# A change to a kernel

A Trainium2 kernel in raw Bass. Each change is traced through the code before it is run; then its result is given, and at the end why.

## The inputs

The reference program's inputs, by name, type and shape:

~~~text
x: float32 [6250, 128]
src: int32 [100000]
dst: int32 [100000]
edge_attr_128: float32 [100000, 128]
edge_type_8: int32 [100000]
L0_gnn_W: float32 [128, 128]
L0_gnn_b: float32 [128]
L0_gnn_We: float32 [128, 128]
L0_gnn_be: float32 [128]
L1_gnn_q_w: float32 [128, 128]
L1_gnn_q_b: float32 [128]
L1_gnn_k_w: float32 [128, 128]
L1_gnn_v_w: float32 [128, 128]
L1_gnn_out_w: float32 [128, 128]
L1_gnn_out_b: float32 [128]
L1_gnn_g1: float32 [128]
L1_gnn_b1: float32 [128]
L1_gnn_lin1_w: float32 [512, 128]
L1_gnn_lin1_b: float32 [512]
L1_gnn_lin2_w: float32 [128, 512]
L1_gnn_lin2_b: float32 [128]
L1_gnn_g2: float32 [128]
L1_gnn_b2: float32 [128]
L2_gnn_W1: float32 [8, 128, 256]
L2_gnn_root1: float32 [128, 256]
L2_gnn_b1: float32 [256]
L2_gnn_W2: float32 [8, 256, 128]
L2_gnn_root2: float32 [256, 128]
L2_gnn_b2: float32 [128]
L3_gnn_Wq: float32 [128, 128]
L3_gnn_bq: float32 [128]
L3_gnn_Wk: float32 [128, 128]
L3_gnn_bk: float32 [128]
L3_gnn_Wv: float32 [128, 128]
L3_gnn_bv: float32 [128]
L3_gnn_Wskip: float32 [128, 128]
L3_gnn_bskip: float32 [128]
L3_gnn_Wgate: float32 [256, 128]
L3_gnn_Wfuse: float32 [128, 128]
~~~

## The kernel

This version passes the check below. Parts that the changes do not touch are left out, as marked.

~~~python
from contextlib import ExitStack
import concourse.bass as bass
from concourse import mybir
P = 128
D = 128
N = 6250
E = 100000
NW = 50
NP = NW * P
REST = N - (N // P) * P
LASTW = N // P
T = 832
TB = 7
TA = TB * P
# ... lines 15 to 17 left out
S = 16
NS = T // S
# ... lines 20 to 30 left out
class Chain:
    def __init__(self, eng, sem):
        self.eng, self.sem, self.n = eng, sem, 0
    def step(self, ins):
        ins.then_inc(self.sem, 1)
        self.n = self.n + 1
        self.eng.wait_ge(self.sem, self.n)
class Semaphores:
    def __init__(self, nc):
        self.nc, self.out = nc, []
# ... lines 41 to 47 left out
            def _(pool):
                nc.clear_and_free_semaphores(out)
        self.out = []
def windows_of(nc, g, engine, first, count=4, at=TA, top=NW - 1):
    _, values = nc.values_load_multi_w_load_instructions(
        g.rows[0:1, bass.ds(first + at, count)], engines=(engine,), min_val=0, max_val=top,
        skip_runtime_bounds_check_because="tile_tables clamps every entry to this range")
    return values
def window_of(nc, g, engine, k):
    _, values = nc.values_load_multi_w_load_instructions(
        g.rows[0:1, bass.ds(k + 2 * TA, 1)], engines=(engine,), min_val=0, max_val=NW - 1,
        skip_runtime_bounds_check_because="the survey ranks the windows 0 to NW - 1")
    return values[0]
# ... lines 61 to 64 left out
class Stage:
    def __init__(self, nc, name):
        self.nc, self.name, self.ctx = nc, name, ExitStack()
    def __enter__(self):
        return self
    def __exit__(self, *a):
        self.ctx.close()
    def sb(self, name, shape, dt=F32):
        return self.ctx.enter_context(self.nc.sbuf_tensor(f"{self.name}_{name}", shape, dt))
    def ps(self, name, shape=(P, 512), dt=F32):
        return self.ctx.enter_context(self.nc.psum_tensor(f"{self.name}_{name}", list(shape), dt))
# ... lines 76 to 83 left out
        dsti, part = st.sb("dsti", [EP, EC], I32), st.sb("part", [EP, EC], I32)
# ... lines 85 to 87 left out
        first = st.sb("first", [P, NW + 1])
# ... lines 89 to 99 left out
        pf, ps = st.ps("pf"), st.ps("ps")
        x_rest, x_in, pairs_in, dst_in, src_in, copied, padf = (
            sem("sv_" + k) for k in ("x_rest", "x_in", "pairs_in", "dst_in", "src_in", "copied", "padf"))
        dv, fell, flagged, counted, counts_in, totalled = (
            sem("sv_" + k) for k in ("dv", "fell", "flagged", "counted", "counts_in", "totalled"))
# ... lines 105 to 145 left out
            def _(pe):
                pe.wait_ge(fell, 1)
                nc.tensor.matmul(pf[0:1, 0:1], falls[:, :], g.ones[0:CP, 0:1], start=True, stop=True).then_inc(flagged, 1)
                pe.wait_ge(counted, 1)
                nc.tensor.matmul(ps[:, 0:NW + 1], g.ones[0:EP, :], below[:, :],
                                 start=True, stop=True).then_inc(counts_in, 1)
# ... lines 152 to 240 left out
def tables(nc, g, sem, a, early, scratch):
    W = 16
    GR = EC // W
    B8 = TB + 1
    K = NW // 5
    EVEN, LAY = 24, 30
    with Stage(nc, "od") as od:
        si, part = od.sb("si", [EP, EC], I32), od.sb("part", [EP, EC], I32)
# ... lines 249 to 259 left out
        less, var, rstd, shift = (st.sb(k, [P, NW]) for k in ("less", "var", "rstd", "shift"))
# ... lines 261 to 263 left out
        ps = st.ps("ps")
        pt = [st.ps("pt0"), st.ps("pt1")]
# ... lines 266 to 463 left out
    S = 4
# ... lines 465 to 467 left out
        part = st.sb("part", [EP, EC], I32)
        digit, mask, run, pos, ones = (st.sb(k, [EP, EC]) for k in ("digit", "mask", "run", "pos", "ones"))
        posi = st.sb("posi", [EP, EC], I32)
        count, total, base = (st.sb(k, [EP, P]) for k in ("count", "total", "base"))
        before = st.sb("before", [EP, EP])
        pay_s, idx_s = st.sb("pay_s", [EP, S, 4], I32), st.sb("idx_s", [EP, S], I32)
        frow = st.sb("frow", [EP, S, D])
        ps, pb = st.ps("ps"), st.ps("pb")
        pld, numbered, counted, mm, placed, staged, passed, out = (
            sem("so" + k) for k in ("_pld", "_numbered", "_counted", "_mm", "_placed", "_staged", "_passed", "_out"))
        sent = [[sem(f"so_sent{k}{s}") for s in range(S)] for k in range(2)]
# ... lines 479 to 593 left out
class Nodes:
    def __init__(self, nc, g, sem, st, name, weights, biases, transposed, scale, queries):
        self.nc, self.g, self.queries, self.scale = nc, g, queries, scale
        self.weights, self.biases, self.transposed = weights, biases, transposed
        self.w, self.bias = st.sb("w", [P, 3 * D]), st.sb("bias", [P, 3 * D])
# ... lines 599 to 610 stand in the diff
    def x_of(self, v):
        return self.g.x[:, bass.ds(v * D, D)]
    def query_of(self, v):
        return self.queries[:, bass.ds(v * D, D)]
    def load(self, sp):
        for k in range(3):
            sp.dma_start(self.w[:, k * D:(k + 1) * D], self.weights[k]).then_inc(self.ld, 16)
            if self.biases[k] is not None:
                sp.dma_start(self.bias[:, k * D:(k + 1) * D], self.biases[k].partition_broadcast(P)).then_inc(self.ld, 16)
    def prepare(self, dve):
# ... lines 621 to 623 left out
        for k in range(3):
            if self.biases[k] is None:
                nc.vector.memset(self.bias[:, k * D:(k + 1) * D], 0.0)
        dve.wait_ge(self.ld, 16 * self.loads)
        c.step(nc.vector.tensor_scalar(self.w[:, 2 * D:], self.w[:, 2 * D:], self.scale, None, ALU.mult))
        nc.vector.tensor_scalar(self.bias[:, 2 * D:], self.bias[:, 2 * D:], self.scale, None,
# ... lines 630 to 637 stand in the diff
        sp.dma_start(self.g.stash_d[:, bass.ds(v * D + NP, D)], self.hc[:, :]).then_inc(self.h_kept, 16)
    def store(self, sp, k):
        v = self.window(mybir.EngineType.SP, k)
        sp.wait_ge(self.biased, k + 1)
        sp.dma_start(self.g.pair_d[bass.ds(v * P, P), :], self.vk[:, :]).then_inc(self.stored, 16)
    def land(self, sp):
        for one in (self.x_kept, self.h_kept, self.stored):
            sp.wait_ge(one, 16 * NW)
    def stats(self, act, k):
        nc = self.nc
        v = self.window(mybir.EngineType.Activation, k)
        act.nop(nofuse=True)
# ... lines 650 to 654 left out
        act.nop(nofuse=True)
# ... lines 656 to 658 left out
        nc.scalar.activation(self.rstd[:, :], self.var[:, :], ACT.Sqrt, bias=self.eps[:, :],
                             scale=1.0 / D).then_inc(self.rooted, 1)
    def scales(self, dve, k):
        nc = self.nc
        dve.wait_ge(self.rooted, k + 1)
# ... lines 664 to 674 stand in the diff
    def turn(self, pe, k):
        pe.wait_ge(self.normed, k + 1)
        self.nc.tensor.transpose(self.pt[:, 0:D], self.hc[:, :], self.g.ident[:, :]).then_inc(self.turned, 1)
    def move(self, act, k):
        act.wait_ge(self.turned, k + 1)
        self.nc.scalar.copy(self.ht[:, :], self.pt[:, 0:D]).then_inc(self.moved, 1)
    def project(self, pe, k, first=False):
        pe.wait_ge(self.moved, k + 1)
# ... lines 683 to 687 left out
    def add_bias(self, dve, k, first=False):
# ... lines 689 to 696 left out
def gather_nodes(nc, g, sem, name, table, index, coef, weights, biases, scale, queries):
    R = 32
    G = 4
    B = 6
    V = 4
    with Stage(nc, name) as st:
        rows = st.sb("rows", [P, R, D])
        sel = st.sb("sel", [P, V, G, P])
        ps = [st.ps(f"ps{b}") for b in range(B)]
        nodes = Nodes(nc, g, sem, st, name, weights, biases, False, scale, queries)
        gathered = [sem(f"{name}_g{r}") for r in range(R // G)]
        sel_made, summed, added = sem(name + "_sel"), sem(name + "_summed"), sem(name + "_added")
        with nc.Block() as block:
            @block.gpsimd
            def _(pool):
                for t in range(MOST):
                    n = t // G
                    if t >= R and t % G == 0:
                        pool.wait_ge(summed, t - R + G)
                    pool.indirect_dma_start(rows[:, t % R, :], None, table, bass.IndirectOffsetOnAxis(index[:, t:t + 1], 0)) \
                        .then_inc(gathered[n % (R // G)], 16)
# ... lines 718 to 730 stand in the diff
            def _(act):
                act.wait_ge(nodes.ready, 1)
                for k in range(NW):
                    act.wait_ge(added, min(S * (k + 3) + 12, T))
# ... lines 735 to 758 left out
            def _(dve):
# ... lines 760 to 780 left out
                for n in range(T // G):
                    i, q = n // (S // G), n % (S // G)
                    if n + 2 < T // G:
                        make_sel(n + 2)
                    for s in range(G):
# ... lines 786 to 796 stand in the diff
    B = 4
    H = 8
    N1 = T // R
    W0 = 2 * D + RELS
    WARM = 6
    acc, table = g.acc0, g.node_d
    DVE_, ACT_, SP_ = mybir.EngineType.DVE, mybir.EngineType.Activation, mybir.EngineType.SP
    with Stage(nc, "l0e") as st:
        rows = st.sb("rows", [P, R, 2 * D])
# ... lines 806 to 811 left out
        deg, both, part, more, has = (st.sb("deg", [P, 1]), st.sb("both", [P, 2]), st.sb("part", [P, 2]), st.sb("more", [P, 1]),
                                      st.sb("has", [P, 1]))
# ... lines 814 to 817 left out
        rstd, shift = st.sb("rstd", [P, 1]), st.sb("shift", [P, 1])
        junk, hc, ht = st.sb("junk", [P, D]), st.sb("hc", [P, D]), st.sb("ht", [P, D])
        vk, prod = st.sb("vk", [P, 2 * D]), st.sb("prod", [P, D])
        ps = [st.ps(f"ps{b}") for b in range(B)]
# ... lines 822 to 836 left out
        def cols(v, n=D):
            return bass.ds(v * n, n)
        with nc.Block() as block:
            @block.gpsimd
            def _(pool):
                for t in range(T):
                    if t >= R and t % G == 0:
                        pool.wait_ge(summed, t - R + G)
                    pool.indirect_dma_start(rows[:, t % R, 0:D], None, table,
                                            bass.IndirectOffsetOnAxis(g.src_i[:, t:t + 1], 0)).then_inc(gathered[t % R], 16)
            @block.sync
            def _(sp):
                def keep_x(k):
                    if here(k):
                        v = window_of(nc, g, SP_, k)
                        sp.wait_ge(x_done, k + 1)
                        sp.dma_start(g.stash_d[:, cols(v)], g.x[:, cols(v)]).then_inc(x_kept, 16)
# ... lines 854 to 858 left out
                def store(k):
                    if here(k):
                        v = window_of(nc, g, SP_, k)
                        sp.wait_ge(halved, k + 1)
                        sp.dma_start(g.pair_d[bass.ds(v * P, P), :], vk[:, :]).then_inc(stored, 16)
# ... lines 864 to 940 left out
                def move(k):
                    act.wait_ge(turned, k + 1)
                    reach(act, projected, k)
                    reach(act, ht_kept, 16 * k)
                    nc.scalar.copy(ht[:, :], ph[:, 0:D]).then_inc(moved, 1)
# ... lines 946 to 998 left out
                def turn(k):
                    pe.wait_ge(normed, k + 1)
                    reach(pe, moved, k)
                    nc.tensor.transpose(ph[:, 0:D], hc[:, :], g.ident[:, :]).then_inc(turned, 1)
# ... lines 1003 to 1037 left out
                def add(t, s, w):
                    dve.wait_ge(summed, t + 1)
                    reach(dve, added, t)
                    one = acc[:, bass.ds(w * W0, W0)]
                    nc.vector.tensor_tensor(one, one, ps[s][:, 0:W0], ALU.add).then_inc(added, 1)
# ... lines 1043 to 1148 left out
def after_first(nc, g, sem):
    W0 = 2 * D + RELS
    acc3 = g.acc0[:, :].rearrange("p (w f) -> p w f", f=W0)
    with Stage(nc, "l0b") as st:
        pc = st.ps("pc")
        dv, restored, lined = (sem("l0b_" + k) for k in ("dv", "restored", "lined"))
        with nc.Block() as block:
            @block.tensor
            def _(pe):
                pe.wait_ge(restored, 1)
                nc.tensor.matmul(pc[:, 0:NS], g.ones[0:1, :], g.dloc[0:1, 0:T:S], start=True, stop=True).then_inc(lined, 1)
            @block.vector
            def _(dve):
                c = Chain(dve, dv)
                late = slice((TB - 1) * P, TB * P)
                nc.vector.tensor_copy(g.dloc[:, late], g.late[:, 0, :]).then_inc(restored, 1)
                nc.vector.tensor_reduce(g.deg[:, :], acc3[:, :, 2 * D:], X, ALU.add)
                nc.vector.tensor_copy(g.src_i[:, late], g.late_src[:, :])
                c.step(nc.vector.tensor_copy(g.rel[:, late], g.late[:, 1, :]))
                nc.vector.tensor_copy(g.count[:, :].rearrange("p (w f) -> p w f", f=RELS), acc3[:, :, 2 * D:])
                nc.vector.scalar_tensor_tensor(g.msg_i[:, :], g.src_i[:, :], float(RELS), g.rel[:, :], ALU.mult, ALU.add)
# ... lines 1170 to 1176 stand in the diff
    R = 48
# ... lines 1178 to 1184 stand in the diff
        wide = st.sb("wide", [P, 2, S, P])
        sel = st.sb("sel", [P, V, G, P])
        ve = st.sb("ve", [P, V, G, aw])
# ... lines 1188 to 1191 left out
        both = st.sb("both", [P, 2 * P])
# ... lines 1193 to 1197 left out
        join = st.sb("join", [P, 2, P])
        top = st.sb("top", [P, P])
# ... lines 1200 to 1209 left out
        ps = [st.ps(f"ps{b}") for b in range(3)]
        px = pb[:, 2 * P:4 * P].rearrange("p (k s h) -> p k s h", k=2, h=HS)
# ... lines 1212 to 1223 left out
        with nc.Block() as block:
            @block.gpsimd
            def _(pool):
                for t in range(MOST):
# ... lines 1228 to 1230 left out
                    pool.indirect_dma_start(rows[:, t % R, :], None, g.pair_d,
# ... lines 1232 to 1239 stand in the diff
                        .then_inc(local_in[b], 16)
                    if s >= 2:
                        sp.wait_ge(fell, s - 1)
                        if first:
                            sp.wait_ge(firsts, s - 1)
                    sp.dma_start(mask[:, b, :, :].rearrange("p k e -> p (k e)"), g.mask_d[s * P:(s + 1) * P, :]) \
# ... lines 1246 to 1251 stand in the diff
                def look_up(n):
                    if n % GS == 0:
                        held["ws"] = windows_of(nc, g, mybir.EngineType.PE, n * G, S)
                    ws = held["ws"][n % GS * G:n % GS * G + G]
# ... lines 1256 to 1295 left out
                def sum_up(t):
# ... lines 1297 to 1301 left out
                    if t >= 6 and t % 2 == 0:
                        pe.wait_ge(added, t - 4)
# ... lines 1304 to 1309 stand in the diff
                    b = s - 1
                    here = 0 <= b < NS
                    if here:
# ... lines 1313 to 1318 stand in the diff
                    if here:
                        hand_back(b)
                    if s < NS:
# ... lines 1322 to 1324 left out
                        turn_weights(b)
# ... lines 1326 to 1331 stand in the diff
                    if s < NS:
                        turn_scores(s)
# ... lines 1334 to 1339 stand in the diff
                    act.wait_ge(selt_made, s + 1)
                    if s >= 2:
                        act.wait_ge(looked, GS * (s - 1))
                    nc.scalar.copy(wide[:, s % 2, :, :], selt[:, s % 2, :, :]).then_inc(widened, 1)
# ... lines 1344 to 1363 left out
                def put_beside(n):
# ... lines 1365 to 1369 left out
                    if first:
                        ins = nc.scalar.copy(ve[:, n % V, :, D:].rearrange("p i (k h) -> p i k h", k=2),
                                             weights[:, b % 2, :, k:k + G, :].rearrange("p k i h -> p i k h"))
                    else:
                        ins = nc.scalar.copy(ve[:, n % V, :, D:], weights[:, b % 2, 0, k:k + G, 0:heads])
                    ins.then_inc(beside, 1)
                act.wait_ge(set_up, 1)
# ... lines 1377 to 1388 stand in the diff
                def make_selt(s):
# ... lines 1390 to 1508 left out
                def add(t):
# ... lines 1510 to 1514 left out
                    if t % S == 0:
                        dve.wait_ge(scaled, 2 * (t // S) + 2)
                    if t >= 1:
                        dve.wait_ge(added, t)
                    part = acc[:, bass.ds(w * aw, aw)]
                    nc.vector.tensor_tensor(part, part, slot(t), ALU.add).then_inc(added, 1)
                nc.vector.memset(over[:, 0:1], FAR)
                nc.vector.memset(back[:, :], FAR)
                nc.vector.memset(scores[:, :, :], 0.0)
# ... lines 1524 to 1532 stand in the diff
                        scan_forward(b)
                    if has_z:
                        add(S * z + 8)
                    if has_b:
# ... lines 1537 to 1547 stand in the diff
                        add(S * z + 10)
                    if has_a:
# ... lines 1550 to 1555 stand in the diff
                    if has_a:
# ... lines 1557 to 1561 left out
                    if has_b:
# ... lines 1563 to 1568 stand in the diff
                    if has_a:
# ... lines 1570 to 1591 left out
                    if has_b:
                        add(S * b + 1)
                        weigh(GS * b + 2)
                        add(S * b + 2)
# ... lines 1596 to 1601 stand in the diff
    K = FF // P
    G = 4
    NG = -(-NW // G)
    PARTS = [0, 4, 16, 28, 40, NW]
# ... lines 1606 to 1610 left out
            acc = sacc.sb("acc", [P, NW * AW])
# ... lines 1612 to 1618 left out
                top, mx, den = (sd.sb(k, [P, NW, H]) for k in ("top", "mx", "den"))
# ... lines 1620 to 1643 left out
                def cols(k):
                    lo, hi = of_group(k)
                    return slice(lo * D, hi * D), (hi - lo) * D
# ... lines 1647 to 1724 left out
                        def mix(k):
                            pe.wait_ge(moved, k + 1)
                            if k >= 2:
                                pe.wait_ge(taken, k - 1)
                            nc.tensor.matmul(po[k % 2][:, 0:cols(k)[1]], ow[:, :], zt[:, k % 2, 0:cols(k)[1]],
                                             start=True, stop=True).then_inc(mixed, 1)
# ... lines 1731 to 1874 left out
def gather_relations(nc, g, sem, name, table, index, width, acc, a):
    R = 16
    G = 4
    B = 5
    LAG = 3
    K3 = 3 * RELS
    with Stage(nc, name) as st:
        rows = st.sb("rows", [P, R, width])
# ... lines 1883 to 1888 left out
        ps = [st.ps(f"ps{b}") for b in range(B)]
        pn = st.ps("pn")
        pt, pm = st.ps("pt"), st.ps("pm")
        pr = pt[:, HID:HID + D]
        w, root, bias = st.sb("w", [P, 2, RELS, D]), st.sb("root", [P, 2, D]), st.sb("bias", [P, D])
        hc, ht = st.sb("hc", [P, HID]), st.sb("ht", [P, 2, HID])
# ... lines 1895 to 1897 left out
        dv, split, selt_made, counted, marked, weighed, coef_made, sel_made, summed, added = (
            sem(f"{name}_{k}") for k in ("dv", "split", "selt", "counted", "marked", "weighed", "coef", "sel", "summed",
                                         "added"))
        ld, picked, turned, moved, rooted, mult, taken, biased, rtaken = (
            sem(f"{name}_{k}") for k in ("ld", "picked", "turned", "moved", "rooted", "mult", "taken", "biased", "rtaken"))
        stored = [sem(f"{name}_stored{b}") for b in range(2)]
        with nc.Block() as block:
            @block.gpsimd
            def _(pool):
                for t in range(MOST):
                    if t >= R and t % G == 0:
                        pool.wait_ge(summed, t - R + G)
                    pool.indirect_dma_start(rows[:, t % R, :], None, table,
                                            bass.IndirectOffsetOnAxis(index[:, t:t + 1], 0)).then_inc(gathered[t % R], 16)
            @block.sync
            def _(sp):
                def store(k):
                    v = window_of(nc, g, mybir.EngineType.SP, k)
                    sp.wait_ge(taken, 2 * k + 2)
                    sp.dma_start(g.msg2_d[bass.ds(v * P, P), :], msg[:, k % 2, :]).then_inc(stored[k % 2], 16)
# ... lines 1918 to 2040 left out
                def add(t, w):
                    dve.wait_ge(summed, t + 1)
                    if t >= 1:
                        dve.wait_ge(added, t)
                    part = acc[:, bass.ds(w * width, width)]
                    nc.vector.tensor_tensor(part, part, ps[t % B][:, 0:width], ALU.add).then_inc(added, 1)
# ... lines 2047 to 2099 left out
def layer2(nc, g, sem, a):
    with Stage(nc, "l2") as st:
        acc = st.sb("acc", [P, NW * HID])
        with Stage(nc, "l2a") as s1:
            W = 5
            K = NW // W
            x3 = g.x[:, :].rearrange("p (w f) -> p w f", f=D)
            w, root, bias = s1.sb("w", [P, RELS, HID]), s1.sb("root", [P, HID]), s1.sb("bias", [P, HID])
            ht = s1.sb("ht", [P, 2, D])
# ... lines 2109 to 2147 left out
                    def move(v):
                        act.wait_ge(turned, v + 1)
                        if v >= 2:
                            act.wait_ge(mult, 4 * (v - 1))
                        nc.scalar.copy(ht[:, v % 2, :], pt[v % 2][:, 0:D]).then_inc(moved, 1)
# ... lines 2153 to 2176 left out
                    def turn(v):
                        pe.wait_ge(normed, v + 1)
                        if v >= 2:
                            pe.wait_ge(moved, v - 1)
                        nc.tensor.transpose(pt[v % 2][:, 0:D], g.h[:, v * D:(v + 1) * D], g.ident[:, :]).then_inc(turned, 1)
# ... lines 2182 to 2235 left out
def layer3(nc, g, sem, a, out):
    H = 2
    AW = D + H
    with Stage(nc, "l3") as st:
        acc = st.sb("acc", [P, NW * AW])
        with Stage(nc, "l3t") as tables:
            queries = tables.sb("queries", [P, NP])
            gather_nodes(nc, g, sem, "l2f", g.msg2_d.rearrange("n (r f) -> (n r) f", r=RELS), g.msg_i, g.coef,
# ... lines 2244 to 2399 stand in the diff
    with ExitStack() as ctx:
        sem = Semaphores(nc)
        def sb(name, shape, dt=F32):
            return ctx.enter_context(nc.sbuf_tensor(name, shape, dt))
# ... lines 2404 to 2406 left out
        g.ident, g.ones = sb("ident", [P, P]), sb("ones", [P, P])
        g.xh = sb("xh", [P, 2 * NP])
# ... lines 2409 to 2415 left out
        g.rows = sb("rows", [1, 2 * TA + P], I32)
        g.deg = sb("deg", [P, NW])
        g.count = sb("count", [P, NW * RELS])
        g.rows_d = nc.dram_tensor("rows_d", (1, 2 * TA + P), I32, kind="Internal").ap()
        g.keys_d = nc.dram_tensor("keys_d", (P + T * P + P,), F32, kind="Internal").ap()
        g.node_d = nc.dram_tensor("node_d", (NP, D), F32, kind="Internal").ap()
        g.pair_d = nc.dram_tensor("pair_d", (NP, 2 * D), F32, kind="Internal").ap()
        g.stash_d = nc.dram_tensor("stash_d", (P, 2 * NP), F32, kind="Internal").ap()
# ... lines 2424 to 2439 left out
        first = middle.enter_context(Stage(nc, "l1t"))
        queries, own = first.sb("queries", [P, NP]), first.sb("own", [P, NW * 8])
# ... lines 2442 to 2474 left out
~~~

## The check

Each version is built for the chip and then run in the instruction-level simulator with its race detector on. The run must end, and the outputs must be finite and agree with the reference within bounds. A version can fail by a data race, a semaphore race, a deadlock, NaN or inf, wrong values, a read of memory that it has not written, or a refusal by the build. The simulator fills memory that was never written with NaN and refuses most reads of bytes that still belong to an earlier tile.

## Change 1, to the kernel above

~~~diff
--- before.py
+++ after.py
@@ -599,12 +599,12 @@
         self.total, self.less, self.var = st.sb("total", [P, 1]), st.sb("less", [P, 1]), st.sb("var", [P, 1])
         self.rstd, self.shift, self.eps = st.sb("rstd", [P, 1]), st.sb("shift", [P, 1]), st.sb("eps", [P, 1])
         self.junk, self.hc, self.ht = st.sb("junk", [P, D]), st.sb("hc", [P, D]), st.sb("ht", [P, D])
-        self.vk = st.sb("vk", [P, 2 * D])
+        self.vk, self.both = st.sb("vk", [P, 2 * D]), st.sb("both", [P, D])
         self.pt, self.po = st.ps("pt"), st.ps("po")
         (self.ld, self.ready, self.squared, self.rooted, self.scaled, self.normed, self.turned, self.moved, self.projected,
-         self.biased, self.queried, self.stored, self.h_kept, self.x_kept, self.dv) = (
+         self.biased, self.queried, self.stored, self.h_kept, self.x_kept, self.joined, self.dv) = (
             sem(f"{name}_{k}") for k in ("ld", "ready", "squared", "rooted", "scaled", "normed", "turned", "moved",
-                                         "projected", "biased", "queried", "stored", "h_kept", "x_kept", "ndv"))
+                                         "projected", "biased", "queried", "stored", "h_kept", "x_kept", "joined", "ndv"))
         self.loads = 3 + sum(b is not None for b in biases)
     def window(self, engine, k):
         return window_of(self.nc, self.g, engine, k)
@@ -630,8 +630,8 @@
                                 ALU.mult).then_inc(self.ready, 1)
     def keep_x(self, sp, k):
         v = self.window(mybir.EngineType.SP, k)
-        sp.wait_ge(self.rooted, k + 1)
-        sp.dma_start(self.g.stash_d[:, bass.ds(v * D, D)], self.x_of(v)).then_inc(self.x_kept, 16)
+        sp.wait_ge(self.joined, k + 1)
+        sp.dma_start(self.g.stash_d[:, bass.ds(v * D, D)], self.both[:, :]).then_inc(self.x_kept, 16)
     def keep_h(self, sp, k):
         v = self.window(mybir.EngineType.SP, k)
         sp.wait_ge(self.normed, k + 1)
@@ -664,11 +664,18 @@
         nc.vector.reciprocal(self.rstd[:, :], self.rstd[:, :]).then_inc(self.scaled, 1)
         dve.wait_ge(self.scaled, 2 * k + 1)
         nc.vector.tensor_tensor(self.shift[:, :], self.less[:, :], self.rstd[:, :], ALU.mult).then_inc(self.scaled, 1)
+    def join(self, dve, k, first=False):
+        v = self.window(mybir.EngineType.DVE, k)
+        dve.wait_ge(self.normed, k + 1)
+        if not first:
+            dve.wait_ge(self.x_kept, 16 * k)
+        self.nc.vector.tensor_tensor(self.both[:, :], self.x_of(v), self.hc[:, :], ALU.add).then_inc(self.joined, 1)
     def norm(self, act, k, first=False):
         v = self.window(mybir.EngineType.Activation, k)
         act.wait_ge(self.scaled, 2 * k + 2)
         if not first:
             act.wait_ge(self.h_kept, 16 * k)
+            act.wait_ge(self.joined, k)
         act.nop(nofuse=True)
         self.nc.scalar.activation(self.hc[:, :], self.x_of(v), ACT.Relu, bias=self.shift[:, :],
                                   scale=self.rstd[:, :]).then_inc(self.normed, 1)
@@ -718,13 +725,11 @@
             @block.sync
             def _(sp):
                 nodes.load(sp)
-                nodes.keep_x(sp, 0)
                 for k in range(NW):
                     nodes.keep_h(sp, k)
+                    nodes.keep_x(sp, k)
                     if k >= 1:
                         nodes.store(sp, k - 1)
-                    if k + 1 < NW:
-                        nodes.keep_x(sp, k + 1)
                 nodes.store(sp, NW - 1)
                 nodes.land(sp)
             @block.scalar
@@ -786,11 +791,14 @@
                         add(n * G + s)
                     if q == 1 and i >= 4:
                         nodes.scales(dve, i - 4)
+                    if q == 2 and i >= 4:
+                        nodes.join(dve, i - 4, first=i == 4)
                     if q == 3 and i >= 4:
                         nodes.add_bias(dve, i - 4, first=i == 4)
                 for k in range(NS - 4, NW):
                     nodes.scales(dve, k)
-                    nodes.add_bias(dve, k, first=False)
+                    nodes.join(dve, k)
+                    nodes.add_bias(dve, k)
 def gather_first(nc, g, sem, a, queries, own):
     R = 16
     G = 4
@@ -1170,7 +1178,135 @@
                 dve.wait_ge(lined, 1)
                 nc.vector.tensor_scalar(g.lead[:, :], pc[:, 0:NS], g.tile_f[:, 0:1], None, ALU.is_equal)
                 nc.vector.tensor_scalar(g.rest[:, :], pc[:, 0:NS], g.tile_f[:, 0:1], None, ALU.not_equal)
-def attention_edges(nc, g, sem, name, heads, queries, first, acc, aw):
+class Outputs:
+    H = 2
+    AW = D + H
+    EACH = NW + 2
+    def __init__(self, nc, g, sem, st, a, out, acc):
+        self.nc, self.g, self.a, self.out, self.acc = nc, g, a, out, acc
+        self.wskip, self.wg, self.wf = st.sb("wskip", [P, D]), st.sb("wg", [P, D]), st.sb("wf", [P, 2, D])
+        self.bs, self.den = st.sb("bs", [P, 1]), st.sb("den", [P, self.H])
+        self.both, self.h = st.sb("o_both", [P, 2, D]), st.sb("o_h", [P, 2, D])
+        self.z, self.ht, self.xt = st.sb("o_z", [P, D]), st.sb("o_ht", [P, D]), st.sb("o_xt", [P, D])
+        self.gates, self.diff = st.sb("o_gates", [P, 2, D]), st.sb("o_diff", [P, 2, D])
+        self.res = st.sb("o_res", [P, 2, D])
+        self.po = st.ps("o_po")
+        (self.ld, self.halved, self.clamped, self.capped, self.shared, self.evened, self.turned, self.moved, self.mixed,
+         self.biased, self.gated, self.acted, self.apart, self.weighed, self.done, self.sent) = (
+            sem(f"l3o_{k}") for k in ("ld", "halved", "clamped", "capped", "shared", "evened", "turned", "moved", "mixed",
+                                      "biased", "gated", "acted", "apart", "weighed", "done", "sent"))
+        self.landed = [sem(f"l3o_landed{b}") for b in range(2)]
+    def window(self, engine, k):
+        return window_of(self.nc, self.g, engine, k) if k < NW else LASTW - 1 + k - NW
+    def cols(self, v, at=0):
+        return bass.ds(v * D + at, D) if not isinstance(v, int) else slice(v * D + at, v * D + at + D)
+    def load(self, sp):
+        a, sent = self.a, self.ld
+        sp.dma_start(self.wskip[:, :], a["L3_gnn_Wskip"]).then_inc(sent, 16)
+        sp.dma_start(self.wg[:, :], a["L3_gnn_Wgate"][0:P, :]).then_inc(sent, 16)
+        sp.dma_start(self.wf[:, 0, :], a["L3_gnn_Wgate"][P:2 * P, :]).then_inc(sent, 16)
+        sp.dma_start(self.wf[:, 1, :], a["L3_gnn_Wfuse"]).then_inc(sent, 16)
+        sp.dma_start(self.bs[:, :], a["L3_gnn_bskip"].rearrange("(p o) -> p o", o=1)).then_inc(sent, 16)
+    def fetch(self, sp, k):
+        v = self.window(mybir.EngineType.SP, k)
+        if k >= 2:
+            sp.wait_ge(self.done, k - 1)
+        sp.dma_start(self.h[:, k % 2, :], self.g.stash_d[:, self.cols(v, NP)]).then_inc(self.landed[k % 2], 16)
+        sp.dma_start(self.both[:, k % 2, :], self.g.stash_d[:, self.cols(v)]).then_inc(self.landed[k % 2], 16)
+    def store(self, sp, k):
+        if k == 0:
+            sp.wait_ge(self.clamped, 1)
+        if k < NW:
+            v = windows_of(self.nc, self.g, mybir.EngineType.SP, k + P // 2, count=1, at=2 * TA, top=LASTW - 1)[0]
+            sp.wait_ge(self.done, k + 1)
+            sp.dma_start(self.out[bass.ds(v * P, P), :], self.res[:, k % 2, :]).then_inc(self.sent, 16)
+            return
+        if k == NW:
+            sp.wait_ge(self.sent, 16 * NW)
+        v = LASTW - 1 + k - NW
+        rows = min(P, N - v * P)
+        sp.wait_ge(self.done, k + 1)
+        sp.dma_start(self.out[v * P:v * P + rows, :], self.res[0:rows, k % 2, :]).then_inc(self.sent, 16)
+    def land(self, sp):
+        sp.wait_ge(self.sent, 16 * self.EACH)
+    def share(self, act, k):
+        nc = self.nc
+        v = self.window(mybir.EngineType.Activation, k)
+        act.wait_ge(self.shared, k + 1)
+        if k >= 1:
+            act.wait_ge(self.mixed, k)
+        for h in range(self.H):
+            at = h * (D // self.H)
+            act.nop(nofuse=True)
+            ins = nc.scalar.activation(self.z[:, at:at + D // self.H], self.acc[:, self.part(v, at, D // self.H)],
+                                       ACT.Copy, scale=self.den[:, h:h + 1])
+        ins.then_inc(self.evened, 1)
+    def part(self, v, at, n):
+        return bass.ds(v * self.AW + at, n) if not isinstance(v, int) else slice(v * self.AW + at, v * self.AW + at + n)
+    def move(self, act, k):
+        act.wait_ge(self.turned, k + 1)
+        if k >= 1:
+            act.wait_ge(self.gated, k)
+        self.nc.scalar.copy(self.ht[:, :], self.po[:, 0:D]).then_inc(self.moved, 1)
+    def shift(self, act, k):
+        act.wait_ge(self.mixed, k + 1)
+        self.nc.scalar.activation(self.xt[:, :], self.po[:, 0:D], ACT.Identity, bias=self.bs[:, 0:1]).then_inc(self.biased, 1)
+    def squash(self, act, k):
+        act.wait_ge(self.gated, k + 1)
+        if k >= 1:
+            act.wait_ge(self.weighed, k)
+        self.nc.scalar.activation(self.gates[:, :, :].rearrange("p k f -> p (k f)"), self.po[:, 0:2 * D],
+                                  ACT.Tanh).then_inc(self.acted, 1)
+    def turn(self, pe, k):
+        pe.wait_ge(self.landed[k % 2], 32 * (k // 2 + 1))
+        if k >= 1:
+            pe.wait_ge(self.acted, k)
+        self.nc.tensor.transpose(self.po[:, 0:D], self.h[:, k % 2, :], self.g.ident[:, :]).then_inc(self.turned, 1)
+    def mix(self, pe, k):
+        pe.wait_ge(self.moved, k + 1)
+        pe.wait_ge(self.evened, k + 1)
+        self.nc.tensor.matmul(self.po[:, 0:D], self.wskip[:, :], self.ht[:, :], start=True, stop=False)
+        self.nc.tensor.matmul(self.po[:, 0:D], self.z[:, :], self.g.ident[:, :], start=False, stop=True).then_inc(self.mixed, 1)
+    def gate(self, pe, k):
+        pe.wait_ge(self.biased, k + 1)
+        self.nc.tensor.matmul(self.po[:, 0:2 * D], self.xt[:, :], self.wf[:, :, :].rearrange("p k f -> p (k f)"),
+                              start=True, stop=False)
+        self.nc.tensor.matmul(self.po[:, 0:D], self.ht[:, :], self.wg[:, :], start=False, stop=True).then_inc(self.gated, 1)
+    def prepare(self, dve):
+        nc, g = self.nc, self.g
+        at = 2 * TA
+        nc.vector.tensor_scalar(g.rows[0:1, at + P // 2:at + P // 2 + NW], g.rows[0:1, at:at + NW], LASTW - 1, None,
+                                ALU.min).then_inc(self.clamped, 1)
+        dve.wait_ge(self.ld, 80)
+        nc.vector.tensor_scalar(self.wg[:, :], self.wg[:, :], 0.5, None, ALU.mult).then_inc(self.halved, 1)
+        nc.vector.tensor_scalar(self.wf[:, 0, :], self.wf[:, 0, :], 0.5, None, ALU.mult).then_inc(self.halved, 1)
+    def cap(self, dve, k):
+        v = self.window(mybir.EngineType.DVE, k)
+        if k >= 1:
+            dve.wait_ge(self.evened, k)
+        self.nc.vector.tensor_scalar(self.den[:, :], self.acc[:, self.part(v, D, self.H)], 0.5, None,
+                                     ALU.max).then_inc(self.capped, 1)
+    def invert(self, dve, k):
+        dve.wait_ge(self.capped, k + 1)
+        self.nc.vector.reciprocal(self.den[:, :], self.den[:, :]).then_inc(self.shared, 1)
+    def take_apart(self, dve, k):
+        dve.wait_ge(self.acted, k + 1)
+        self.nc.vector.tensor_tensor(self.diff[:, 0, :], self.gates[:, 1, :], self.h[:, k % 2, :],
+                                     ALU.subtract).then_inc(self.apart, 1)
+    def weigh(self, dve, k):
+        dve.wait_ge(self.apart, k + 1)
+        if k >= 1:
+            dve.wait_ge(self.done, k)
+        self.nc.vector.scalar_tensor_tensor(self.diff[:, 1, :], self.gates[:, 0, :], 1.0, self.diff[:, 0, :],
+                                            ALU.add, ALU.mult).then_inc(self.weighed, 1)
+    def finish(self, dve, k):
+        dve.wait_ge(self.weighed, k + 1)
+        dve.wait_ge(self.landed[k % 2], 32 * (k // 2 + 1))
+        if k >= 2:
+            dve.wait_ge(self.sent, 16 * (k - 1))
+        self.nc.vector.scalar_tensor_tensor(self.res[:, k % 2, :], self.diff[:, 1, :], 0.5, self.both[:, k % 2, :],
+                                            ALU.mult, ALU.add).then_inc(self.done, 1)
+def attention_edges(nc, g, sem, name, heads, queries, first, acc, aw, outputs=None):
     HD = D // heads
     G = 4
     GS = S // G
@@ -1178,7 +1314,10 @@
     RG = R // G
     V = 4
     own = 2 * heads if first else heads
+    late = outputs is not None
+    LAG = 5
     with Stage(nc, name) as st:
+        o = outputs(st) if late else None
         rows = g.xh[:, 0:R * 2 * D].rearrange("p (r f) -> p r f", f=2 * D)
         local = st.sb("local", [P, 2, S * P], BF16)
         selt = st.sb("selt", [P, 2, S, P], BF16)
@@ -1232,8 +1371,15 @@
                                             bass.IndirectOffsetOnAxis(g.src_i[:, t:t + 1], 0)).then_inc(gathered[n % RG], 16)
             @block.sync
             def _(sp):
+                if late:
+                    o.load(sp)
+                    o.fetch(sp, 0)
+                    o.fetch(sp, 1)
                 for s in range(NS):
                     b = s % 2
+                    if late and s >= LAG + 2:
+                        o.store(sp, s - LAG - 2)
+                        o.fetch(sp, s - LAG)
                     if s >= 2:
                         sp.wait_ge(selt_made, s - 1)
                     sp.dma_start(local[:, b, :], g.local_d[s * S * P:(s + 1) * S * P].partition_broadcast(P)) \
@@ -1246,6 +1392,12 @@
                         .then_inc(mask_in[b], 16)
                     sp.dma_start(ends[:, b, :, :], view(g.ends_d.tensor, s * S, [[0, HS], [TA, 2], [1, S]])) \
                         .then_inc(mask_in[b], 16)
+                if late:
+                    for k in range(NS - LAG - 2, o.EACH):
+                        o.store(sp, k)
+                        if k + 2 < o.EACH:
+                            o.fetch(sp, k + 2)
+                    o.land(sp)
             @block.tensor
             def _(pe):
                 held = {}
@@ -1304,6 +1456,8 @@
                     nc.tensor.matmul(slot(t), sel[:, n % V, t % G, :], ve[:, n % V, t % G, :],
                                      start=True, stop=True).then_inc(summed, 1)
                 pe.wait_ge(set_up, 1)
+                if late:
+                    pe.wait_ge(o.halved, 2)
                 look_up(0)
                 look_up(1)
                 for s in range(NS + 2):
@@ -1313,6 +1467,8 @@
                         summarise(b)
                     if s < NS:
                         look_up(GS * s + 2)
+                    if late and s >= LAG:
+                        o.turn(pe, s - LAG)
                     if b >= 1:
                         sum_up(S * (b - 1) + 14)
                         sum_up(S * (b - 1) + 15)
@@ -1326,6 +1482,8 @@
                     if s < NS - 1:
                         look_up(GS * s + 4)
                         look_up(GS * s + 5)
+                    if late and s >= LAG:
+                        o.mix(pe, s - LAG)
                     if here:
                         for k in range(4):
                             sum_up(S * b + k)
@@ -1334,6 +1492,13 @@
                     if here:
                         for k in range(4, 14):
                             sum_up(S * b + k)
+                    if late and s >= LAG:
+                        o.gate(pe, s - LAG)
+                if late:
+                    for k in range(NS + 2 - LAG, o.EACH):
+                        o.turn(pe, k)
+                        o.mix(pe, k)
+                        o.gate(pe, k)
             @block.scalar
             def _(act):
                 def widen(s):
@@ -1377,12 +1542,27 @@
                 widen(0)
                 widen(1)
                 for b in range(NS):
+                    k = b + 1 - LAG
+                    if late and k >= 1:
+                        o.squash(act, k - 1)
                     if b + 2 < NS:
                         widen(b + 2)
+                    if late and k >= 0:
+                        o.share(act, k)
+                        o.move(act, k)
                     exps(b)
                     take_weights(b)
                     for j in range(GS):
                         put_beside(GS * b + j)
+                    if late and k >= 0:
+                        o.shift(act, k)
+                if late:
+                    o.squash(act, NS - LAG)
+                    for k in range(NS + 1 - LAG, o.EACH):
+                        o.share(act, k)
+                        o.move(act, k)
+                        o.shift(act, k)
+                        o.squash(act, k)
             @block.vector
             def _(dve):
                 windows = {}
@@ -1524,9 +1704,14 @@
                 nc.vector.memset(diag[:, :], 0.0)
                 nc.vector.memset(acc[:, :], 0.0).then_inc(set_up, 1)
                 make_selt(0)
+                if late:
+                    o.prepare(dve)
                 for s in range(NS + 2):
                     b, z = s - 1, s - 2
                     has_a, has_b, has_z = s < NS, 0 <= b < NS, z >= 0
+                    if late and s >= LAG:
+                        dve.wait_ge(added, S * (s - 2) + 8)
+                        o.cap(dve, s - LAG)
                     if has_a:
                         product(GS * s)
                     if has_b:
@@ -1537,11 +1722,15 @@
                         scan_back(b)
                     if has_z:
                         add(S * z + 9)
+                    if late and s >= LAG:
+                        o.invert(dve, s - LAG)
                     if has_a:
                         reduce(GS * s)
                     if has_b:
                         spread_ends(b)
                         make_sel(GS * b)
+                    if late and s >= LAG + 1:
+                        o.take_apart(dve, s - LAG - 1)
                     if s + 1 < NS:
                         make_selt(s + 1)
                     if has_z:
@@ -1550,6 +1739,8 @@
                         product(GS * s + 1)
                     if has_z:
                         add(S * z + 11)
+                    if late and s >= LAG + 1:
+                        o.weigh(dve, s - LAG - 1)
                     if has_b:
                         scan_carries(b)
                         make_sel(GS * b + 1)
@@ -1563,6 +1754,8 @@
                         pick(b)
                     if has_z:
                         add(S * z + 13)
+                    if late and s >= LAG + 1:
+                        o.finish(dve, s - LAG - 1)
                     if has_b:
                         pick_sum(b)
                         make_sel(GS * b + 2)
@@ -1596,6 +1789,15 @@
                         weigh(GS * b + 3)
                         for k in range(3, 8):
                             add(S * b + k)
+                if late:
+                    dve.wait_ge(added, T)
+                    for k in range(NS + 1 - LAG, o.EACH):
+                        if k >= NS + 2 - LAG:
+                            o.cap(dve, k)
+                            o.invert(dve, k)
+                        o.take_apart(dve, k)
+                        o.weigh(dve, k)
+                        o.finish(dve, k)
 def layer1(nc, g, sem, a, queries, own):
     H = 8
     AW = D + 2 * H
@@ -2244,156 +2446,8 @@
                          [a["L3_gnn_Wv"], a["L3_gnn_Wk"], a["L3_gnn_Wq"]],
                          [a["L3_gnn_bv"], a["L3_gnn_bk"], a["L3_gnn_bq"]], 64.0 ** -0.5, queries)
             sem.give_back()
-            attention_edges(nc, g, sem, "l3te", H, queries, False, acc, AW)
-        acc3 = acc[:, :].rearrange("p (w f) -> p w f", f=AW)
-        with Stage(nc, "l3o") as so:
-            W = 10
-            K = NW // W
-            den = so.sb("den", [P, NW, H])
-            wskip, wg, wf = so.sb("wskip", [P, D]), so.sb("wg", [P, D]), so.sb("wf", [P, 2, D])
-            bs = so.sb("bs", [P, 1])
-            ht, xt = so.sb("ht", [P, 4, D]), so.sb("xt", [P, 3, D])
-            gates = so.sb("gates", [P, 3, 2, D])
-            diff = so.sb("diff", [P, 3, 2, D])
-            pt = [so.ps(f"pt{b}") for b in range(2)]
-            px = [so.ps(f"px{b}") for b in range(3)]
-            pg = [so.ps(f"pg{b}") for b in range(3)]
-            ld, dv, halved, scaled, turned, moved, mixed, biased, gated, acted, apart, weighed, joined, summed, sent = (
-                sem("l3o_" + k) for k in ("ld", "dv", "halved", "scaled", "turned", "moved", "mixed", "biased", "gated",
-                                          "acted", "apart", "weighed", "joined", "summed", "sent"))
-            h_in = [sem(f"l3o_h_in{k}") for k in range(K)]
-            x_in = [sem(f"l3o_x_in{k}") for k in range(K)]
-            with nc.Block() as block:
-                @block.sync
-                def _(sp):
-                    def fetch(k, start, landed):
-                        cols = slice(start + k * W * D, start + (k + 1) * W * D)
-                        sp.dma_start(g.xh[:, cols], g.stash_d[:, cols]).then_inc(landed, 16)
-                    fetch(0, NP, h_in[0])
-                    sp.dma_start(wskip[:, :], a["L3_gnn_Wskip"]).then_inc(ld, 16)
-                    sp.dma_start(wg[:, :], a["L3_gnn_Wgate"][0:P, :]).then_inc(ld, 16)
-                    sp.dma_start(wf[:, 0, :], a["L3_gnn_Wgate"][P:2 * P, :]).then_inc(ld, 16)
-                    sp.dma_start(wf[:, 1, :], a["L3_gnn_Wfuse"]).then_inc(ld, 16)
-                    sp.dma_start(bs[:, :], a["L3_gnn_bskip"].rearrange("(p o) -> p o", o=1)).then_inc(ld, 16)
-                    fetch(0, 0, x_in[0])
-                    for k in range(1, K):
-                        fetch(k, NP, h_in[k])
-                        fetch(k, 0, x_in[k])
-                    for k in range(K):
-                        v0, v1 = k * W, min((k + 1) * W, LASTW)
-                        sp.wait_ge(summed, (k + 1) * W)
-                        sp.dma_start(out[v0 * P:v1 * P, :].rearrange("(w p) f -> p w f", p=P),
-                                     g.x[:, v0 * D:v1 * D].rearrange("p (w f) -> p w f", f=D)).then_inc(sent, 16)
-                    sp.dma_start(out[LASTW * P:N, :], g.x[0:REST, LASTW * D:(LASTW + 1) * D]).then_inc(sent, 16)
-                    sp.wait_ge(sent, 16 * (K + 1))
-                @block.gpsimd
-                def _(pool):
-                    for k in range(K):
-                        cols = slice(k * W * D, (k + 1) * W * D)
-                        pool.wait_ge(h_in[k], 16)
-                        pool.wait_ge(x_in[k], 16)
-                        nc.gpsimd.tensor_tensor(g.x[:, cols], g.x[:, cols], g.h[:, cols], ALU.add).then_inc(joined, 1)
-                @block.scalar
-                def _(act):
-                    def move(v):
-                        act.wait_ge(turned, v + 1)
-                        if v >= 4:
-                            act.wait_ge(gated, v - 3)
-                        nc.scalar.copy(ht[:, v % 4, :], pt[v % 2][:, 0:D]).then_inc(moved, 1)
-                    def shift(v):
-                        act.wait_ge(mixed, v + 1)
-                        if v >= 3:
-                            act.wait_ge(gated, v - 2)
-                        nc.scalar.activation(xt[:, v % 3, :], px[v % 3][:, 0:D], ACT.Identity,
-                                             bias=bs[:, 0:1]).then_inc(biased, 1)
-                    def squash(v):
-                        act.wait_ge(gated, v + 1)
-                        if v >= 3:
-                            act.wait_ge(weighed, v - 2)
-                        nc.scalar.activation(gates[:, v % 3, :, :].rearrange("p k f -> p (k f)"), pg[v % 3][:, 0:2 * D],
-                                             ACT.Tanh).then_inc(acted, 1)
-                    act.wait_ge(ld, 80)
-                    move(0)
-                    move(1)
-                    shift(0)
-                    for v in range(NW):
-                        if v + 2 < NW:
-                            move(v + 2)
-                        if v + 1 < NW:
-                            shift(v + 1)
-                        squash(v)
-                @block.tensor
-                def _(pe):
-                    def turn(v):
-                        if v % W == 0:
-                            pe.wait_ge(h_in[v // W], 16)
-                        if v >= 2:
-                            pe.wait_ge(moved, v - 1)
-                        nc.tensor.transpose(pt[v % 2][:, 0:D], g.h[:, v * D:(v + 1) * D], g.ident[:, :]).then_inc(turned, 1)
-                    def mix(v):
-                        pe.wait_ge(moved, v + 1)
-                        if v % W == 0:
-                            pe.wait_ge(scaled, v // W + 1)
-                        if v >= 3:
-                            pe.wait_ge(biased, v - 2)
-                        nc.tensor.matmul(px[v % 3][:, 0:D], wskip[:, :], ht[:, v % 4, :], start=True, stop=False)
-                        nc.tensor.matmul(px[v % 3][:, 0:D], acc3[:, v, 0:D], g.ident[:, :],
-                                         start=False, stop=True).then_inc(mixed, 1)
-                    def gate(v):
-                        pe.wait_ge(biased, v + 1)
-                        if v >= 3:
-                            pe.wait_ge(acted, v - 2)
-                        nc.tensor.matmul(pg[v % 3][:, 0:2 * D], xt[:, v % 3, :], wf[:, :, :].rearrange("p k f -> p (k f)"),
-                                         start=True, stop=False)
-                        nc.tensor.matmul(pg[v % 3][:, 0:D], ht[:, v % 4, :], wg[:, :], start=False, stop=True) \
-                            .then_inc(gated, 1)
-                    pe.wait_ge(halved, 1)
-                    turn(0)
-                    turn(1)
-                    mix(0)
-                    for v in range(NW):
-                        if v + 2 < NW:
-                            turn(v + 2)
-                        if v + 1 < NW:
-                            mix(v + 1)
-                        gate(v)
-                @block.vector
-                def _(dve):
-                    c = Chain(dve, dv)
-                    c.step(nc.vector.tensor_scalar(den[:, :, :], acc3[:, :, D:], 0.5, None, ALU.max))
-                    c.step(nc.vector.reciprocal(den[:, :, :], den[:, :, :]))
-                    for k in range(K):
-                        ws = slice(k * W, (k + 1) * W)
-                        zk = acc3[:, ws, 0:D].rearrange("p w (h d) -> p w h d", h=H)
-                        nc.vector.tensor_tensor(zk, zk, den[:, ws, :].unsqueeze(3).broadcast_to([P, W, H, 64]),
-                                                ALU.mult).then_inc(scaled, 1)
-                        if k == 0:
-                            dve.wait_ge(ld, 80)
-                            nc.vector.tensor_scalar(wg[:, :], wg[:, :], 0.5, None, ALU.mult)
-                            c.step(nc.vector.tensor_scalar(wf[:, 0, :], wf[:, 0, :], 0.5, None, ALU.mult))
-                            nc.vector.engine_nop().then_inc(halved, 1)
-                    def part(v):
-                        dve.wait_ge(acted, v + 1)
-                        if v >= 3:
-                            dve.wait_ge(summed, v - 2)
-                        nc.vector.tensor_tensor(diff[:, v % 3, 0, :], gates[:, v % 3, 1, :], g.h[:, v * D:(v + 1) * D],
-                                                ALU.subtract).then_inc(apart, 1)
-                    def weigh(v):
-                        dve.wait_ge(apart, v + 1)
-                        nc.vector.scalar_tensor_tensor(diff[:, v % 3, 1, :], gates[:, v % 3, 0, :], 1.0, diff[:, v % 3, 0, :],
-                                                       ALU.add, ALU.mult).then_inc(weighed, 1)
-                    def add(v):
-                        xv = g.x[:, v * D:(v + 1) * D]
-                        if v % W == 0:
-                            dve.wait_ge(joined, v // W + 1)
-                        dve.wait_ge(weighed, v + 1)
-                        nc.vector.scalar_tensor_tensor(xv, diff[:, v % 3, 1, :], 0.5, xv, ALU.mult, ALU.add).then_inc(summed, 1)
-                    part(0)
-                    for v in range(NW):
-                        weigh(v)
-                        if v + 1 < NW:
-                            part(v + 1)
-                        add(v)
+            attention_edges(nc, g, sem, "l3te", H, queries, False, acc, AW,
+                            lambda st: Outputs(nc, g, sem, st, a, out, acc))
 class Held:
     pass
 def gnn_stack(nc, a, out):
~~~

### Trace

1. Hunks in order.
- Nodes.__init__: adds the SBUF tile `both` [P, D] and the semaphore `joined`.
- keep_x: now waits `joined` and stores `both`, no longer x.
- join: new DVE add. norm: gains a wait on `joined`.
- gather_nodes: SP now issues keep_h(k), keep_x(k), store(k-1). DVE calls join at q == 2 and in the tail.
- Outputs: new class with tiles, one PSUM bank `o_po`, sixteen semaphores and `landed[2]`. It writes g.rows at 2*TA+64.
- attention_edges: `outputs` argument and LAG = 5, with output steps woven into the SP, PE, ACT and DVE loops, plus tails.
- layer3: the stage l3o is removed, including its Pool join, the `h_in`/`x_in` fetches and the final stores.

2. Node part. Is `both` safe? join(k) waits `self.normed, k + 1`, and for k >= 1 it waits `self.x_kept, 16 * k`. keep_x(k-1) is the last DMA issued on that semaphore, so 16k is its full count. hc is rewritten by norm(k) only after `act.wait_ge(self.joined, k)`. The reads of x and hc are therefore protected.

3. Can the new SP order in gather_nodes stall? For k = 0, keep_h waits normed 1 and keep_x waits joined 1. For k = 1, keep_h waits normed 2, keep_x waits joined 2, and store(0) waits biased 1. DVE has scales(0) in i = 4 at q = 1, join(0) at q = 2 and add_bias(0) at q = 3. norm(1) needs h_kept 16 and joined 1, both produced earlier. join(1) needs x_kept 16, issued on SP once joined reached 1. In the tail, k = 48 and 49 follow scales, join, add_bias. No cycle appears in the printed lines.

4. Outputs setup. `load` issues five DMAs on ld, 80 in all, and `prepare` waits 80. `halved` receives 2 and PE waits 2. g.rows has length 2*TA+128. The clamped entries occupy offsets 64 to 113 of the last 128, while the ranks occupy 0 to 49, so they are disjoint and in bounds. SP waits `clamped` before its first read of them.

5. Bank `o_po`. turn(k) waits acted k, move waits turned, mix waits moved and evened, shift waits mixed, gate waits biased, and squash waits gated. Each use follows the previous reader. In gate the first matmul has start=True over 0:2D, and the second adds on 0:D with start=False, so it accumulates as the Trainium skill's PSUM page describes. The total bank count depends on left-out lines.

6. Trip counts. PE turns 0..48 in the loop and 49..51 in the tail. ACT shares 0..47 in the loop and squashes 0..46, then squash(47) and 48..51. DVE caps 0..48 and finishes 0..47 in the loop, then caps 49..51 and finishes 48..51. SP stores 0..44 and fetches 0..46, then stores 45..51 and fetches 47..51. All four streams cover 52.

7. Relative order of PE, ACT and DVE for k = 0. DVE s = 5 does cap(0), then invert(0). PE s = 5 does turn(0), mix(0) and gate(0). ACT b = 4 does share(0), move(0) and shift(0), and b = 5 opens with squash(0). DVE s = 6 does take_apart(0), which needs acted 1. ACT b = 5 reaches squash(0) after gate(0) at PE s = 5. Whether scan_forward(4), ahead of invert(0), needs exps(4) lies in left-out lines; nothing printed shows a cycle there.

8. SP against DVE. SP iteration s begins, for s >= 7, with
`o.store(sp, s - LAG - 2)` and `o.fetch(sp, s - LAG)`,
and only then issues `sp.dma_start(local[:, b, :], g.local_d[s * S * P:...])`. At s = 7 this is store(0), which executes `sp.wait_ge(self.clamped, 1)` and then `sp.wait_ge(self.done, k + 1)`, that is done >= 1. local for s = 7 is behind that wait.

9. Who raises done to 1? finish(0), called by DVE under `if late and s >= LAG + 1: o.finish(dve, s - LAG - 1)`, hence at DVE s = 6. The printed order within DVE iteration 6 is: cap(1), product, scans, invert(1), reduce, make_sel, take_apart(0), `if s + 1 < NS: make_selt(s + 1)`, product, add, weigh(0), scan_carries, and later finish(0). So make_selt(7) stands before finish(0) in the DVE's program order.

10. Does make_selt(7) need local block 7? Its body is left out. The indexing is fixed by what surrounds it: SP reuses slot s % 2 of `local` after `sp.wait_ge(selt_made, s - 1)`, that is after make_selt(0..s-2), so make_selt(s-2) is the reader of block s-2. ACT takes `selt[:, s % 2]` after selt_made s+1. make_selt(0) runs before the loop and make_selt(s+1) inside it. Thus make_selt(7) builds from block 7 in slot 1. Its arrival is the fourth DMA on local_in[1] (s = 1, 3, 5, 7), count 64, and only 48 has been issued.

11. Could SP have issued block 7 ahead? The loop issues exactly one local DMA per iteration, and the prefetch before the loop holds only o.load, fetch(0) and fetch(1). Iteration 6 has no output step (6 < 7) and issues block 6. Iteration 7 stops in store(0). Even without the store, fetch(2) waits `self.done, k - 1` = 1 before block 7. SP waits for finish(0), the DVE waits in make_selt(7) for local block 7, and each is behind the other. The VectorE queue is strict FIFO per the Trainium skill's PSUM page, so finish(0) cannot pass make_selt(7). The cycle closes on every schedule.

12. finish(k) waits `self.sent, 16 * (k - 1)`, and store(k-1) may be issued on the one semaphore `sent` while store(k-2) is still in flight. The Trainium skill's DMA page warns that two DMAs in flight on one semaphore can fill such a count. The first such wait is in finish(2) at DVE s = 8, beyond the stall. Windows 47, 48 and 49 all store to rows of window 47 in the k < NW branch. If their ranks are adjacent, two such stores may be unordered, a possible DRAM race, again later.

13. Weighing. The stall at DVE s = 6 and SP s = 7 of l3te is certain and comes before the `sent` wait of finish(2) at s = 8 and the output overlap. The forecast is that the run stops with SP waiting on l3o_done and the DVE waiting for the local block of step 7.

Verdict before the run: it deadlocks (chance of passing: 3 in 100).

### Result

The version deadlocked.

~~~text
DeadlockException: Deadlock detected!
simulate(): machine quiescent with 5 timeline(s) still parked — deadlock:
  Core 0: DVE waits for SP, SP waits for DVE.
  The program has branches, so an instruction said to be still to come may never run.
  Core 0: DVE is stuck at I-110217 (EventSemaphore, just before kernel.py:1573): l3te_local1 (Sem131) is 48 and must be >= 64. SP I-93250 (DMACopy, kernel.py:1385) would add 16, but comes 7 instructions after I-129757, where SP is stuck; 22 more instructions would add to it.
  Core 0: SP is stuck at I-129757 (FusedRegOps, just before kernel.py:1222): l3o_done (Sem114) is 0 and must be >= 1. DVE I-110289 (TensorScalarPtr, kernel.py:1307) would add 1, but comes 29 instructions after I-110217, where DVE is stuck; 51 more instructions would add to it.
  Core 0: PE is stuck at I-96003 (EventSemaphore, just before kernel.py:1432): l3te_carried (Sem145) is 10 and must be >= 12. DVE I-110246 (TensorScalarPtr, kernel.py:1619) would add 1, but comes 12 instructions after I-110217, where DVE is stuck; 93 more instructions would add to it.
  Core 0: PL is stuck at I-90882 (RegisterMove, just before kernel.py:1370): l3te_weighted (Sem161) is 20 and must be >= 21. DVE I-110344 (TensorTensor, kernel.py:1685) would add 1, but comes 57 instructions after I-110217, where DVE is stuck; 187 more instructions would add to it.
  ... the rest is left out
~~~

## Trying a fix

Steps 8 to 11 found it: DVE at l3te_local1 48 of 64 is make_selt(7) wanting block 7; SP at l3o_done 0 of 1 is store(0) wanting finish(0). Loads must precede output steps. For step 12's `sent` count and overlapping stores, each store also awaits its predecessor.

~~~diff
--- before.py
+++ after.py
@@ -1217,4 +1217,6 @@
         if k == 0:
             sp.wait_ge(self.clamped, 1)
+        else:
+            sp.wait_ge(self.sent, 16 * k)
         if k < NW:
             v = windows_of(self.nc, self.g, mybir.EngineType.SP, k + P // 2, count=1, at=2 * TA, top=LASTW - 1)[0]
@@ -1378,7 +1380,4 @@
                 for s in range(NS):
                     b = s % 2
-                    if late and s >= LAG + 2:
-                        o.store(sp, s - LAG - 2)
-                        o.fetch(sp, s - LAG)
                     if s >= 2:
                         sp.wait_ge(selt_made, s - 1)
@@ -1393,4 +1392,7 @@
                     sp.dma_start(ends[:, b, :, :], view(g.ends_d.tensor, s * S, [[0, HS], [TA, 2], [1, S]])) \
                         .then_inc(mask_in[b], 16)
+                    if late and s >= LAG + 2:
+                        o.store(sp, s - LAG - 2)
+                        o.fetch(sp, s - LAG)
                 if late:
                     for k in range(NS - LAG - 2, o.EACH):
~~~

SP now issues block s before it waits for finish(s - 7), which the DVE reaches in iteration s - 1, after make_selt(s). Fetch(s - 5) needs that same finish, so turn(s - 5) is served. Waiting `sent` at 16 * k orders all 52 stores and makes every count in finish exact. The left-out waits, and whether a window is complete at cap(k) after 16 * k + 56 adds, remain risks that the stall may have hidden. Chance of passing: 82 in 100.

The patched version passed the check.

The run confirms that SP, DVE, PE and ACT all end with the outputs in bounds; the patched version was not run on a chip. The moved calls cure the cycle. The `sent` wait, tested by no run alone, gives up any overlap of successive stores; a semaphore per `res` slot would settle finish's count with less order. So the count alone does not need each store to await its predecessor. It leaves the wait under `if k == NW:` redundant, which could go. The feared left-out waits and the 16 * k + 56 bound did not fail.

## Why change 1 failed

The deciding rule comes from the code: an engine's wait holds everything behind it in that engine's program. Before the change SP's loop held no wait on `done`, since the outputs had a block of their own, l3o, after the edges. The same waits would hang a chip (not run).

The trace in hindsight. The forecast was right. Steps 8 to 11 decided it, and their 48, 64 and done >= 1 match the message. Step 10 inferred the left-out body of make_selt from its surroundings, and the message bears it out. Step 7 left open whether `scan_forward` could block earlier; the result shows that DVE got past s = 5. Step 12's suspects, the count of `sent` shared by store(k-2) and store(k-1) and the clamped stores to window 47, lay beyond the stall, so the first run says nothing of them. The patched version orders both with one wait, so its pass does not show whether the check would have objected. The window 47 rows are in any case rewritten after `sp.wait_ge(self.sent, 16 * NW)`.

To carry over. When output stores are woven into a loading loop, find for each new wait which trip of the producing engine raises it. Then check whether anything ahead of that raise in the producer's program needs, directly or through another engine, something that the waiting engine issues only after the wait.
